# A change to a kernel

A Trainium2 kernel in Tile for eight cores. Each change is traced through the code before it is run; then its result is given, and at the end why.

## The inputs

From the reference program:

~~~python
kernel_name = 'mk_recurrent_d1_jaxref_r8_4fe92c'
~~~

The reference program's inputs, by name, type and shape, before any split over the cores:

~~~text
L0_attn_x: bfloat16 [8, 512, 128]
L0_attn_uv_w: bfloat16 [128, 256]
L0_attn_o_w: bfloat16 [128, 128]
L0_attn_rpe_pos_w: bfloat16 [1, 32]
L0_attn_rpe_ln_w: bfloat16 [3, 32]
L0_attn_rpe_ln_b: bfloat16 [3, 32]
L0_attn_rpe_fc_w: bfloat16 [3, 32, 32]
L0_attn_rpe_out_ln_w: bfloat16 [32]
L0_attn_rpe_out_ln_b: bfloat16 [32]
L0_attn_rpe_out_w: bfloat16 [32, 128]
L0_ffn_W1: bfloat16 [8, 128, 512]
L0_ffn_b1: bfloat16 [8, 512]
L0_ffn_W2: bfloat16 [8, 512, 128]
L0_ffn_b2: bfloat16 [8, 128]
L0_ffn_Wr: bfloat16 [128, 8]
L0_ffn_br: bfloat16 [8]
L0_ffn_gamma: bfloat16 [128]
L0_ffn_beta: bfloat16 [128]
~~~

## The kernel

This version passes the check below.

~~~python
import ml_dtypes
import numpy as np
import concourse.bass as bass
from concourse import mybir
from concourse.libnrt import PhysicalAddress
from concourse.replica_groups import get_dma_mask_from_physical, logical_to_physical_core_id
F32 = mybir.dt.float32
BF = mybir.dt.bfloat16
U32 = mybir.dt.uint32
AF = mybir.ActivationFunctionType
ALU = mybir.AluOpType
AX = mybir.AxisListType
ET = mybir.EngineType
EPS = 1e-5
def input_shard_spec():
    return {"L0_attn_x": (("core_a", "core_b", "hbm"), None, None)}
def _tables():
    idx = (4 * np.arange(128)[None, :] + np.arange(4)[:, None]).reshape(-1)
    k = idx.astype(np.float64) + 0.5
    def cs(rows):
        ang = 2 * np.pi * np.outer(rows, k) / 1024.0
        t = np.stack([np.cos(ang), np.sin(ang)], 1)
        t = t.reshape(4, 128, 2, 512).transpose(1, 0, 2, 3)
        return np.ascontiguousarray(t).astype(ml_dtypes.bfloat16)
    half = cs(idx + 0.5)
    whole = cs(idx.astype(np.float64))
    whole = np.ascontiguousarray(whole.reshape(128, 4, 2, 2, 256).transpose(3, 0, 1, 2, 4))
    q = np.arange(128)
    pack = np.zeros((128, 64 + 24 + 8), np.float32)
    pack[:, :64] = np.eye(128).astype(ml_dtypes.bfloat16).view(np.float32)
    for r in range(8):
        p = 4 * q + r // 2
        pos = p if r % 2 == 0 else -(p + 1)
        pack[:, 64 + 3 * r] = pos
        pack[:, 65 + 3 * r] = pos.astype(np.float64) ** 2
        pack[:, 66 + 3 * r] = np.where(np.abs(pos) < 512, 0.99 ** np.abs(pos) / 1024.0, 0.0)
    pack[:, 88:96] = np.arange(8)[None, :]
    return half, whole, pack
def kernel(tc, ins, outs):
    nc = tc.nc
    out = outs[0]
    half_np, whole_np, pack_np = _tables()
    half_d = nc.inline_tensor(half_np, name="dft_half")
    whole_d = nc.inline_tensor(whole_np, name="dft_whole")
    pack_d = nc.inline_tensor(pack_np, name="const_pack")
    x = ins["L0_attn_x"]
    V, A, G, T, S = nc.vector, nc.scalar, nc.gpsimd, nc.tensor, nc.sync
    with (
        tc.sbuf_pool(name="sb", bufs=1) as sb,
        tc.psum_pool(name="ps", bufs=1) as ps,
        tc.manual_schedule(engines={ET.PE, ET.Activation, ET.DVE, ET.Pool, ET.SP}),
    ):
        def st_(shape, dt, name):
            return sb.tile(shape, dt, name=name)
        def pt(shape, dt, name, tag):
            return ps.tile(shape, dt, name=name, tag=tag)
        xt = st_([128, 4, 128], BF, "xt")
        S.dma_start(out=xt[:], in_=x[0].rearrange("(p c) d -> p c d", p=128))
        pack = st_([128, 96], F32, "pack")
        S.dma_start(out=pack[:], in_=pack_d[:, :])
        wrow = st_([128, 32], BF, "wrow")
        S.dma_start(out=wrow[:], in_=ins["L0_attn_rpe_pos_w"][:, :].to_broadcast([128, 32]))
        wr = st_([128, 8], BF, "wr")
        S.dma_start(out=wr[:], in_=ins["L0_ffn_Wr"][:, :])
        uvw = st_([128, 256], BF, "uvw")
        S.dma_start(out=uvw[:], in_=ins["L0_attn_uv_w"][:, :])
        whole = [st_([128, 4, 2, 256], BF, f"whole{i}") for i in range(2)]
        half = st_([128, 4, 2, 512], BF, "half")
        b1all = st_([128, 8, 4], BF, "b1all")
        S.dma_start(out=b1all[:], in_=ins["L0_ffn_b1"][:, :].rearrange("e (p c) -> p e c", c=4))
        for i in range(2):
            S.dma_start(out=whole[i][:], in_=whole_d[i])
        fcw = st_([32, 3, 32], BF, "fcw")
        A.dma_start(out=fcw[:], in_=ins["L0_attn_rpe_fc_w"][:, :, :].rearrange("l f g -> f l g"))
        roww = st_([32, 128], BF, "roww")
        A.dma_start(out=roww[:], in_=ins["L0_attn_rpe_out_w"][:, :])
        A.preload_act_table(AF.Sqrt)
        zero_row = st_([128, 512], BF, "zero_row")
        V.memset(zero_row[:], 0.0)
        br = st_([1, 8], BF, "br")
        G.dma_start(out=br[:], in_=ins["L0_ffn_br"][:].rearrange("(o e) -> o e", o=1))
        lnp = st_([32, 8], BF, "lnp")
        with nc.allow_non_contiguous_dma(reason="small"):
            G.dma_start(out=lnp[:, 0:3], in_=ins["L0_attn_rpe_ln_w"][:, :].rearrange("l f -> f l"))
            G.dma_start(out=lnp[:, 4:7], in_=ins["L0_attn_rpe_ln_b"][:, :].rearrange("l f -> f l"))
            G.dma_start(out=lnp[:, 3:4], in_=ins["L0_attn_rpe_out_ln_w"][:].rearrange("(f o) -> f o", o=1))
            G.dma_start(out=lnp[:, 7:8], in_=ins["L0_attn_rpe_out_ln_b"][:].rearrange("(f o) -> f o", o=1))
        mhalf = st_([128, 4], F32, "mhalf")
        G.memset(mhalf[:], -0.5)
        eps = st_([128, 1], F32, "eps")
        V.memset(eps[:], EPS)
        ones_bf = st_([128, 128], BF, "ones_bf")
        V.memset(ones_bf[:], 1.0)
        pid = V.partition_id()
        ident = pack[:, 0:64].bitcast(BF)
        iota8 = pack[:, 88:96]
        wu = pt([128, 512], F32, "wu", "b5")
        def fill(n, w=512):
            for _ in range(n):
                T.matmul(wu[:, 0:w], lhsT=zero_row[:, 0:128], rhs=zero_row[:, 0:w], start=True, stop=True)
        fill(9)
        cs_ps = pt([128, 8], F32, "cs_ps", "b6")
        T.matmul(cs_ps[:], lhsT=ones_bf[:], rhs=wr[:], start=True, stop=True)
        st = st_([128, 4, 6], F32, "st")
        mv = st_([128, 4, 2], F32, "mv")
        for c in range(4):
            V.bn_stats(st[:, c], xt[:, c])
        for c in range(4):
            V.bn_aggr(mv[:, c], st[:, c])
        sd = st_([128, 4], F32, "sd")
        A.activation(sd[:], mv[:, :, 1], AF.Sqrt, bias=eps[:, 0:1])
        A.preload_act_table(AF.Silu)
        tab = st_([128, 3], F32, "tab")
        V.tensor_copy(tab[:], pack[:, bass.ds(pid * 3 + 64, 3)])
        wst = st_([128, 6], F32, "wst")
        wmv = st_([128, 2], F32, "wmv")
        V.bn_stats(wst[:], wrow[:])
        fs = st_([32, 3], F32, "fs")
        V.reduce_sum(fs[:], fcw[:], axis=AX.X)
        V.bn_aggr(wmv[:], wst[:])
        rr = [st_([128, 1], F32, f"rr{i}") for i in range(4)]
        ve = [st_([128, 1], F32, f"ve{i}") for i in range(4)]
        rn = st_([128, 2, 4], F32, "rn")
        hl = st_([128, 2, 4], BF, "hl")
        V.reciprocal(rn[:, 0], sd[:])
        with nc.allow_low_precision(reason="high part; the low part holds the rest"):
            V.reciprocal(hl[:, 0], sd[:])
        V.tensor_scalar(ve[0][:], tab[:, 1:2], wmv[:, 1:2], EPS, ALU.mult, ALU.add)
        G.tensor_tensor(rr[0][:], ve[0][:], mhalf[:, 0:1], ALU.pow)
        V.tensor_sub(hl[:, 1], rn[:, 0], hl[:, 0])
        V.scalar_tensor_tensor(rn[:, 1], mv[:, :, 0], -1.0, rn[:, 0], ALU.mult, ALU.mult)
        m_ps = pt([128, 1], F32, "m_ps", "b7")
        for z in range(2):
            for c in range(4):
                T.matmul(m_ps[:], lhsT=xt[:, c], rhs=hl[:, z, c : c + 1], start=(z + c == 0), stop=(z + c == 4))
        wrc = st_([128, 8], F32, "wrc")
        V.tensor_scalar(wrc[:], wr[:], 1.0 / 512.0, None, ALU.mult)
        fn = st_([32, 3], F32, "fn")
        V.tensor_scalar(fn[:], fs[:], -1.0 / 32.0, None, ALU.mult)
        wrf = st_([128, 8], F32, "wrf")
        V.scalar_tensor_tensor(wrf[:], cs_ps[:], -1.0 / 65536.0, wrc[:], ALU.mult, ALU.add)
        wc = st_([128, 32], F32, "wc")
        hn = [st_([128, 32], BF, f"hn{i}") for i in range(4)]
        V.tensor_scalar(wc[:], wrow[:], wmv[:, 0:1], tab[:, 0:1], ALU.subtract, ALU.mult)
        fcc = st_([32, 3, 32], BF, "fcc")
        V.tensor_scalar(fcc[:, 0], fcw[:, 0], fn[:, 0:1], None, ALU.add)
        xn = st_([128, 4, 128], BF, "xn")
        def norm_v(c):
            V.tensor_scalar(xn[:, c], xt[:, c], rn[:, 0, c : c + 1], rn[:, 1, c : c + 1], ALU.mult, ALU.add)
        def norm_a(c):
            A.activation(xn[:, c], xt[:, c], AF.Identity, scale=rn[:, 0, c : c + 1], bias=rn[:, 1, c : c + 1])
        mb = st_([128, 1], F32, "mb")
        V.tensor_copy(mb[:], m_ps[:])
        fill(1)
        lg_ps = pt([128, 8], F32, "lg_ps", "b7")
        T.matmul(lg_ps[:], lhsT=mb[:].to_broadcast([128, 128]), rhs=wrf[:], start=True, stop=False)
        T.matmul(lg_ps[:], lhsT=ones_bf[0:1, :], rhs=br[:], start=False, stop=True)
        norm_v(0)
        norm_a(2)
        norm_a(3)
        V.tensor_scalar(hn[0][:], wc[:], rr[0][:, 0:1], None, ALU.mult)
        xnT_ps = pt([128, 4, 128], BF, "xnT_ps", "b1")
        hT0 = pt([32, 128], BF, "hT0", "b0")
        T.transpose(xnT_ps[:, 0], xn[:, 0], ident)
        T.transpose(hT0[:], hn[0][:], ident)
        T.transpose(xnT_ps[:, 2], xn[:, 2], ident)
        norm_v(1)
        ls = st_([128, 8], F32, "ls")
        V.max(ls[:], lg_ps[:])
        T.transpose(xnT_ps[:, 1], xn[:, 1], ident)
        lnf = st_([32, 8], F32, "lnf")
        V.tensor_copy(lnf[:], lnp[:])
        ix = st_([128, 8], U32, "ix")
        V.max_index(ix[:], ls[:], lg_ps[:])
        T.transpose(xnT_ps[:, 3], xn[:, 3], ident)
        fill(2)
        a = [st_([32, 128], BF, f"a{i}") for i in range(4)]
        A.activation(a[0][:], hT0[:], AF.Silu, scale=lnf[:, 0:1], bias=lnf[:, 4:5])
        w1 = [st_([128, 512], BF, f"w1_{k}") for k in range(2)]
        w2 = [st_([128, 4, 128], BF, f"w2_{k}") for k in range(2)]
        b2 = [st_([1, 128], BF, f"b2_{k}") for k in range(2)]
        ev = []
        for k in range(2):
            e = S.value_load(ix[0:1, k : k + 1], min_val=0, max_val=7)
            ev.append(e)
            S.dma_start(out=w1[k][:], in_=ins["L0_ffn_W1"][bass.ds(e, 1), :, :].rearrange("e d f -> (e d) f"))
        for k in range(2):
            S.dma_start(out=w2[k][:], in_=ins["L0_ffn_W2"][bass.ds(ev[k], 1), :, :].rearrange("e (p c) d -> (e p) c d", p=128))
        for k in range(2):
            S.dma_start(out=b2[k][:], in_=ins["L0_ffn_b2"][bass.ds(ev[k], 1), :])
        for i in range(2):
            S.dma_start(out=half[:, 2 * i : 2 * i + 2], in_=half_d[:, 2 * i : 2 * i + 2])
        ow = st_([128, 128], BF, "ow")
        S.dma_start(out=ow[:], in_=ins["L0_attn_o_w"][:, :])
        gam = st_([128, 128], BF, "gam")
        bet = st_([128, 128], BF, "bet")
        S.dma_start(out=gam[:], in_=ins["L0_ffn_gamma"][:].rearrange("(o e) -> o e", o=1).to_broadcast([128, 128]))
        S.dma_start(out=bet[:], in_=ins["L0_ffn_beta"][:].rearrange("(o e) -> o e", o=1).to_broadcast([128, 128]))
        xnT = st_([128, 4, 128], BF, "xnT")
        xnT_f = xnT[:].rearrange("d c t -> d (c t)")
        V.tensor_copy(xnT[:], xnT_ps[:])
        def rpe_mm(i):
            h = pt([128, 32], F32, f"h{i + 1}", "b0")
            T.matmul(h[:], lhsT=a[i][:], rhs=fcc[:, i], start=True, stop=True)
            return h
        scr = st_([128, 32], F32, "scr")
        hb = [st_([128, 32], F32, f"hb{i}") for i in range(4)]
        def rpe_stat(i, h):
            V.tensor_copy(hb[i][:], h[:])
            V.tensor_tensor_reduce(scr[:], h[:], hb[i][:], 1.0 / 32.0, EPS, ALU.mult, ALU.add, ve[i][:])
            G.tensor_tensor(rr[i][:], ve[i][:], mhalf[:, 0:1], ALU.pow)
        def rpe_norm(i):
            V.tensor_scalar(hn[i][:], hb[i][:], rr[i][:, 0:1], None, ALU.mult)
        def rpe_t(i, tag):
            t = pt([32, 128], BF, f"hT{i}{tag}", tag)
            T.transpose(t[:], hn[i][:], ident)
            return t
        def rpe_tanh(i, t, t2):
            th = st_([32, 128], F32, f"rth{i}")
            z = st_([32, 128], F32, f"rz{i}")
            V.tensor_scalar(z[:], t[:], lnf[:, i : i + 1], lnf[:, 4 + i : 5 + i], ALU.mult, ALU.add)
            A.activation(th[:], t2[:], AF.Tanh, scale=lnh[:, i : i + 1], bias=lnh[:, 4 + i : 5 + i])
            V.scalar_tensor_tensor(a[i][:], th[:], 1.0, z[:], ALU.add, ALU.mult)
        h1 = rpe_mm(0)
        rpe_stat(1, h1)
        v_ps = pt([128, 4, 128], F32, "v_ps", "b1")
        for c in range(4):
            T.matmul(v_ps[:, c], lhsT=xnT[:, c], rhs=uvw[:, 128:256], start=True, stop=True)
        u_ps = pt([128, 512], F32, "u_ps", "b2")
        T.matmul(u_ps[:], lhsT=uvw[:, 0:128], rhs=xnT_f, start=True, stop=True)
        fill(1)
        v = st_([128, 4, 128], BF, "v")
        uT = st_([128, 512], BF, "uT")
        A.activation(v[:], v_ps[:], AF.Silu)
        vp = [pt([128, 2, 2, 128], F32, f"vp{i}", f"b{3 + i}") for i in range(2)]
        vh = [st_([128, 2, 2, 128], BF, f"vh{i}") for i in range(2)]
        vs = [st_([128, 2, 2, 128], BF, f"vs{i}") for i in range(2)]
        def vfwd(i, kc):
            for t in range(2):
                for c in range(4):
                    T.matmul(vp[i][:, t, kc], lhsT=whole[i][:, c, t, kc * 128 : kc * 128 + 128], rhs=v[:, c], start=(c == 0), stop=(c == 3))
        nmax = st_([128, 1], F32, "nmax")
        V.tensor_scalar(nmax[:], ls[:, 0:1], -0.5, None, ALU.mult)
        lnh = st_([32, 8], F32, "lnh")
        V.tensor_scalar(lnh[:], lnf[:], 0.5, None, ALU.mult)
        ixf = st_([128, 2], F32, "ixf")
        V.tensor_copy(ixf[:], ix[:, 0:2])
        V.tensor_scalar(fcc[:, 1], fcw[:, 1], fn[:, 1:2], None, ALU.add)
        oh = st_([128, 2, 8], F32, "oh")
        V.tensor_tensor(oh[:], ixf[:].unsqueeze(2).to_broadcast([128, 2, 8]), iota8.unsqueeze(1).to_broadcast([128, 2, 8]), ALU.is_equal)
        rpe_norm(1)
        V.tensor_scalar(fcc[:, 2], fcw[:, 2], fn[:, 2:3], 0.5, ALU.add, ALU.mult)
        t1 = rpe_t(1, "b0")
        A.activation(a[1][:], t1[:], AF.Silu, scale=lnf[:, 1:2], bias=lnf[:, 5:6])
        vfwd(0, 0)
        b1m = st_([128, 2, 4, 8], F32, "b1m")
        b1s = st_([128, 2, 4], F32, "b1s")
        b1v = b1all[:].rearrange("p e c -> p c e")
        for k in range(2):
            V.tensor_tensor(b1m[:, k], b1v, oh[:, k].unsqueeze(1).to_broadcast([128, 4, 8]), ALU.mult)
        V.reduce_sum(b1s[:], b1m[:], axis=AX.X)
        h2 = rpe_mm(1)
        rt = st_([128, 8], F32, "rt")
        A.activation(rt[:], ls[:], AF.Tanh, scale=0.5, bias=nmax[:, 0:1])
        A.activation(uT[:], u_ps[:], AF.Silu)
        A.preload_act_table(AF.Gelu)
        rpe_stat(2, h2)
        vfwd(0, 1)
        vfwd(1, 0)
        vfwd(1, 1)
        ra = st_([128, 8], F32, "ra")
        V.tensor_scalar(ra[:], rt[:], -1.0, 1.0, ALU.mult, ALU.add)
        rq = st_([128, 8], F32, "rq")
        V.reciprocal(rq[:], ra[:])
        zs = st_([128, 1], F32, "zs")
        V.reduce_sum(zs[:], rq[:], axis=AX.X)
        rpe_norm(2)
        zz = st_([128, 1], F32, "zz")
        V.tensor_scalar(zz[:], zs[:], -4.0, None, ALU.add)
        rz = st_([128, 1], F32, "rz")
        V.reciprocal(rz[:], zz[:])
        g_ps = pt([128, 4, 128], F32, "g_ps", "b7")
        T.matmul(g_ps[:].rearrange("p c d -> p (c d)"), lhsT=zero_row[:, 0:128], rhs=zero_row[:], start=True, stop=False)
        t2 = rpe_t(2, "b0")
        t2b = rpe_t(2, "b1")
        for c in range(4):
            T.matmul(g_ps[:, c], lhsT=xnT[:, c], rhs=ident, start=False, stop=False)
        rpe_tanh(2, t2, t2b)
        dd = st_([128, 1], F32, "dd")
        V.tensor_scalar(dd[:], rq[:, 1:2], -1.0, rz[:, 0:1], ALU.add, ALU.mult)
        th = st_([128, 1], F32, "th")
        w2s = [st_([128, 4, 128], BF, f"w2s_{k}") for k in range(2)]
        hs = {}
        def up(k, f):
            h_ps = pt([128, 512], F32, f"hp_{k}_{f}", f"b{5 + f % 2}")
            T.matmul(h_ps[:], lhsT=w1[k][:].rearrange("d (p c) -> d c p", c=4)[:, f], rhs=xnT_f, start=True, stop=True)
            h = st_([128, 4, 128], BF, f"h_{k}_{f}")
            A.activation(h[:].rearrange("p c t -> p (c t)"), h_ps[:], AF.Gelu, bias=b1s[:, k, f : f + 1])
            hs[k, f] = h
        def down(k, f, stop=False):
            for c in range(4):
                T.matmul(g_ps[:, c], lhsT=hs[k, f][:, c], rhs=w2s[k][:, f], start=False, stop=stop and c == 3)
        up(0, 0)
        A.activation(th[:], dd[:], AF.Tanh, scale=0.5)
        up(0, 1)
        h3 = rpe_mm(2)
        rpe_stat(3, h3)
        tw = st_([128, 2], F32, "tw")
        V.tensor_scalar(tw[:, 0:1], th[:], -0.5, 0.5, ALU.mult, ALU.add)
        V.tensor_scalar(tw[:, 1:2], th[:], 0.5, 0.5, ALU.mult, ALU.add)
        V.tensor_scalar(w2s[0][:], w2[0][:], tw[:, 0:1], None, ALU.mult)
        rpe_norm(3)
        up(0, 2)
        down(0, 0)
        up(0, 3)
        t3 = rpe_t(3, "b0")
        t3b = rpe_t(3, "b1")
        rpe_tanh(3, t3, t3b)
        down(0, 1)
        up(1, 0)
        down(0, 2)
        tt_ps = pt([128, 128], F32, "tt_ps", "b0")
        T.matmul(tt_ps[:], lhsT=a[3][:], rhs=roww[:], start=True, stop=True)
        tmine = st_([128, 128], BF, "tmine")
        V.tensor_scalar(tmine[:], tt_ps[:], tab[:, 2:3], None, ALU.mult)
        tall = st_([128, 8, 128], BF, "tall")
        with tc.collective(replica_groups=[list(range(8))], shared_outs=[tall[:]], sems=1) as cc:
            inc = cc.remote_dma_broadcast_einops(tall[:], tmine[:], remote_sem=cc.sems[0], repeat="R p f -> S p R f")
            cc.wait_inc(cc.sems[0], inc, acquire=[tall[:]])
        V.tensor_scalar(w2s[1][:], w2[1][:], tw[:, 1:2], None, ALU.mult)
        V.tensor_copy(vh[0][:], vp[0][:])
        V.tensor_copy(vh[1][:], vp[1][:])
        bt = st_([1, 128], F32, "bt")
        V.tensor_scalar(bt[:], b2[0][:], tw[0:1, 0:1], None, ALU.mult)
        for i in range(2):
            for t in range(2):
                V.tensor_copy(vs[i][:, t], vh[i][:, 1 - t])
        bc = st_([1, 128], BF, "bc")
        V.scalar_tensor_tensor(bc[:], b2[1][:], tw[0:1, 1:2], bt[:], ALU.mult, ALU.add)
        up(1, 1)
        down(0, 3)
        up(1, 2)
        down(1, 0)
        up(1, 3)
        down(1, 1)
        T.matmul(g_ps[:], lhsT=ones_bf[0:1, :], rhs=bc[:].unsqueeze(1).to_broadcast([1, 4, 128]), start=False, stop=False)
        down(1, 2)
        down(1, 3, stop=True)
        A.preload_act_table(AF.Silu)
        tv = tall[:].rearrange("p (c s) d -> p c s d", s=2)
        ceo = st_([128, 2, 4, 128], BF, "ceo")
        V.tensor_add(ceo[:, 0], tv[:, :, 0], tv[:, :, 1])
        V.tensor_sub(ceo[:, 1], tv[:, :, 0], tv[:, :, 1])
        ap_ = [pt([128, 2, 2, 128], F32, f"ap{i}", f"b{1 + i}") for i in range(2)]
        ah = [st_([128, 2, 2, 128], BF, f"ah{i}") for i in range(2)]
        for i in range(2):
            for t in range(2):
                for kc in range(2):
                    kk = 2 * i + kc
                    for c in range(4):
                        T.matmul(ap_[i][:, t, kc], lhsT=half[:, c, t, kk * 128 : kk * 128 + 128], rhs=ceo[:, t, c], start=(c == 0), stop=(c == 3))
        gst = st_([128, 4, 6], F32, "gst")
        gmv = st_([128, 4, 2], F32, "gmv")
        gr = st_([128, 4], F32, "gr")
        gv = st_([128, 4], F32, "gv")
        gnb = st_([128, 4], F32, "gnb")
        gn = st_([128, 4, 128], BF, "gn")
        gm = st_([128, 4, 128], BF, "gm")
        gb = st_([128, 4, 128], BF, "gb")
        gs = st_([128, 4, 128], BF, "gs")
        for j in range(2):
            w = slice(2 * j, 2 * j + 2)
            for c in (2 * j, 2 * j + 1):
                V.bn_stats(gst[:, c], g_ps[:, c])
            for c in (2 * j, 2 * j + 1):
                V.bn_aggr(gmv[:, c], gst[:, c])
            V.tensor_scalar(gv[:, w], gmv[:, w, 1], EPS, None, ALU.add)
            G.tensor_tensor(gr[:, w], gv[:, w], mhalf[:, 0:2], ALU.pow)
        yh = [st_([128, 2, 2, 128], BF, f"yh{i}") for i in range(2)]
        y_ps = [pt([128, 256], F32, f"y_ps{j}", f"b{3 + j}") for j in range(2)]
        def products(i):
            P = st_([128, 2, 2, 128], BF, f"P{i}")
            Q = st_([128, 2, 2, 128], BF, f"Q{i}")
            V.tensor_mul(P[:], vh[i][:], ah[i][:])
            V.tensor_mul(Q[:], vs[i][:], ah[i][:])
            V.tensor_sub(yh[i][:, 0], P[:, 0], P[:, 1])
            V.tensor_add(yh[i][:, 1], Q[:, 0], Q[:, 1])
        def inverse(i, j):
            for t in range(2):
                for kc in range(2):
                    T.matmul(y_ps[j][:], lhsT=yh[i][:, t, kc], rhs=half[:, 2 * i + kc, t, 256 * j : 256 * j + 256], start=(i + kc + t == 0), stop=(i + kc + t == 3))
        def gate(j):
            w = slice(2 * j, 2 * j + 2)
            for c in (2 * j, 2 * j + 1):
                A.activation(gn[:, c], g_ps[:, c], AF.Identity, scale=gr[:, c : c + 1], bias=gnb[:, c : c + 1])
            G.tensor_mul(gm[:, w], gn[:, w], gam[:].unsqueeze(1).to_broadcast([128, 2, 128]))
            G.tensor_add(gb[:, w], gm[:, w], bet[:].unsqueeze(1).to_broadcast([128, 2, 128]))
        A.copy(ah[0][:], ap_[0][:])
        products(0)
        V.scalar_tensor_tensor(gnb[:], gmv[:, :, 0], -1.0, gr[:], ALU.mult, ALU.mult)
        A.copy(ah[1][:], ap_[1][:])
        gate(0)
        gate(1)
        for j in range(2):
            A.activation(gs[:, 2 * j : 2 * j + 2], gb[:, 2 * j : 2 * j + 2], AF.Silu)
        inverse(0, 0)
        inverse(0, 1)
        products(1)
        inverse(1, 0)
        inverse(1, 1)
        zT = [st_([128, 256], BF, f"zT{j}") for j in range(2)]
        o = [st_([128, 2, 128], BF, f"o{j}") for j in range(2)]
        sg = [st_([128, 2, 128], BF, f"sg{j}") for j in range(2)]
        sp = [pt([128, 2, 128], F32, f"s_ps{j}", f"b{5 + j}") for j in range(2)]
        V.tensor_mul(zT[0][:], y_ps[0][:], uT[:, 0:256])
        V.tensor_mul(zT[1][:], y_ps[1][:], uT[:, 256:512])
        for j in range(2):
            for c in range(2):
                T.matmul(sp[j][:, c], lhsT=zT[j][:, c * 128 : c * 128 + 128], rhs=ow[:], start=True, stop=True)
        V.tensor_mul(sg[0][:], sp[0][:], gs[:, 0:2])
        V.tensor_mul(sg[1][:], sp[1][:], gs[:, 2:4])
        for j in range(2):
            V.tensor_add(o[j][:], sg[j][:], xt[:, 2 * j : 2 * j + 2])
        oall = [st_([128, 8, 256], BF, f"oall{j}") for j in range(2)]
        groups = [(1, 2, 3), (4, 5, 6, 7)]
        with tc.collective(replica_groups=[list(range(8))], shared_outs=[oall[0][:], oall[1][:]], sems=4) as cc:
            for arm in tc.SwitchCoreId([ET.Pool, ET.SP], n=256):
                base = arm.logical - arm.logical % 8
                rank = arm.logical % 8
                phys = [logical_to_physical_core_id(base + r, arm.node_id_4, trn_type="TRN2") for r in range(8)]
                masks = [get_dma_mask_from_physical(p, phys[0]) for p in phys]
                dst = PhysicalAddress.from_phys(phys[0])
                of = [o[j][:].rearrange("p c d -> p (c d)") for j in range(2)]
                if rank == 0:
                    cc.wait_entry_barrier(synchronizes=[oall[0][:], oall[1][:]])
                    for j in range(2):
                        S.dma_start(out=out[0].rearrange("(p c) d -> p (c d)", p=128)[:, 256 * j : 256 * j + 256], in_=of[j])
                        for q, rs in enumerate(groups):
                            cc.wait_inc(cc.sems[2 * j + q], sum(bin(masks[r]).count("1") for r in rs), acquire=[oall[j][:, rs[0] : rs[-1] + 1]])
                            S.dma_start(
                                out=out[rs[0] : rs[-1] + 1].rearrange("r (p c) d -> p r (c d)", p=128)[:, :, 256 * j : 256 * j + 256],
                                in_=oall[j][:, rs[0] : rs[-1] + 1],
                            )
                else:
                    q = 0 if rank < 4 else 1
                    for j in range(2):
                        cc.remote_dma(oall[j][:, rank], of[j], remote_sem=cc.sems[2 * j + q], pid=dst.pnc, routing_id=arm.pa.rid, dma_engine_mask=masks[rank])
~~~

## The check

Each version is built for the chip and then run in the instruction-level simulator with its race detector on. The run must end, and the outputs must be finite and agree with the reference within bounds. A version can fail by a data race, a semaphore race, a deadlock, NaN or inf, wrong values, a read of memory that it has not written, or a refusal by the build. The simulator fills memory that was never written with NaN and refuses most reads of bytes that still belong to an earlier tile. Tile gives a tile its slot at its first write; tiles of one tag take their slots in the order in which the code first writes them, while other ready work may be reordered; a deadlock over slots is found when the kernel is built. The race detector takes semaphore waits and drains, with what follows from them, as order. Queue order serves between TensorE's matmuls and transposes, except in the row-tile case below; on another engine it does not order a compute instruction's write after an earlier compute instruction's read, whatever the distance. It also counts as data races, when nothing orders them, two engines on one PSUM bank and 32-partition quadrant, reads included; two matmuls from different row tiles of one tiling mode into one bank and quadrant; and two Pool instructions in which different Q7 cores both read or both write the same 16 partitions, the cores being counted from each operand's start partition. A wait on an engine's compute instruction covers its earlier compute instructions. Most reads of SBUF or PSUM bytes last written under another tensor's name are refused, padding included.

## Change 1, to the kernel above

~~~diff
--- before.py
+++ after.py
@@ -232,6 +232,24 @@
         v = st_([128, 4, 128], BF, "v")
         uT = st_([128, 512], BF, "uT")
         A.activation(v[:], v_ps[:], AF.Silu)
+        A.activation(uT[:], u_ps[:], AF.Silu)
+        w2s = [st_([128, 4, 128], BF, f"w2s_{k}") for k in range(2)]
+        b1s = st_([128, 2, 4], F32, "b1s")
+        hs = {}
+        def up_mm(k, f):
+            h_ps = pt([128, 512], F32, f"hp_{k}_{f}", f"b{5 + f % 2}")
+            T.matmul(h_ps[:], lhsT=w1[k][:].rearrange("d (p c) -> d c p", c=4)[:, f], rhs=xnT_f, start=True, stop=True)
+            hs[k, f] = h_ps
+        def up_act(k, f):
+            h = st_([128, 4, 128], BF, f"h_{k}_{f}")
+            A.activation(h[:].rearrange("p c t -> p (c t)"), hs[k, f][:], AF.Gelu, bias=b1s[:, k, f : f + 1])
+            hs[k, f] = h
+        def up(k, f):
+            up_mm(k, f)
+            up_act(k, f)
+        def down(k, f, stop=False):
+            for c in range(4):
+                T.matmul(g_ps[:, c], lhsT=hs[k, f][:, c], rhs=w2s[k][:, f], start=False, stop=stop and c == 3)
         vp = [pt([128, 2, 2, 128], F32, f"vp{i}", f"b{3 + i}") for i in range(2)]
         vh = [st_([128, 2, 2, 128], BF, f"vh{i}") for i in range(2)]
         vs = [st_([128, 2, 2, 128], BF, f"vs{i}") for i in range(2)]
@@ -254,7 +272,6 @@
         A.activation(a[1][:], t1[:], AF.Silu, scale=lnf[:, 1:2], bias=lnf[:, 5:6])
         vfwd(0, 0)
         b1m = st_([128, 2, 4, 8], F32, "b1m")
-        b1s = st_([128, 2, 4], F32, "b1s")
         b1v = b1all[:].rearrange("p e c -> p c e")
         for k in range(2):
             V.tensor_tensor(b1m[:, k], b1v, oh[:, k].unsqueeze(1).to_broadcast([128, 4, 8]), ALU.mult)
@@ -262,12 +279,11 @@
         h2 = rpe_mm(1)
         rt = st_([128, 8], F32, "rt")
         A.activation(rt[:], ls[:], AF.Tanh, scale=0.5, bias=nmax[:, 0:1])
-        A.activation(uT[:], u_ps[:], AF.Silu)
         A.preload_act_table(AF.Gelu)
         rpe_stat(2, h2)
         vfwd(0, 1)
         vfwd(1, 0)
-        vfwd(1, 1)
+        up_mm(0, 0)
         ra = st_([128, 8], F32, "ra")
         V.tensor_scalar(ra[:], rt[:], -1.0, 1.0, ALU.mult, ALU.add)
         rq = st_([128, 8], F32, "rq")
@@ -279,64 +295,54 @@
         V.tensor_scalar(zz[:], zs[:], -4.0, None, ALU.add)
         rz = st_([128, 1], F32, "rz")
         V.reciprocal(rz[:], zz[:])
-        g_ps = pt([128, 4, 128], F32, "g_ps", "b7")
-        T.matmul(g_ps[:].rearrange("p c d -> p (c d)"), lhsT=zero_row[:, 0:128], rhs=zero_row[:], start=True, stop=False)
+        up_act(0, 0)
         t2 = rpe_t(2, "b0")
         t2b = rpe_t(2, "b1")
-        for c in range(4):
-            T.matmul(g_ps[:, c], lhsT=xnT[:, c], rhs=ident, start=False, stop=False)
+        vfwd(1, 1)
         rpe_tanh(2, t2, t2b)
+        g_ps = pt([128, 4, 128], F32, "g_ps", "b7")
         dd = st_([128, 1], F32, "dd")
         V.tensor_scalar(dd[:], rq[:, 1:2], -1.0, rz[:, 0:1], ALU.add, ALU.mult)
         th = st_([128, 1], F32, "th")
-        w2s = [st_([128, 4, 128], BF, f"w2s_{k}") for k in range(2)]
-        hs = {}
-        def up(k, f):
-            h_ps = pt([128, 512], F32, f"hp_{k}_{f}", f"b{5 + f % 2}")
-            T.matmul(h_ps[:], lhsT=w1[k][:].rearrange("d (p c) -> d c p", c=4)[:, f], rhs=xnT_f, start=True, stop=True)
-            h = st_([128, 4, 128], BF, f"h_{k}_{f}")
-            A.activation(h[:].rearrange("p c t -> p (c t)"), h_ps[:], AF.Gelu, bias=b1s[:, k, f : f + 1])
-            hs[k, f] = h
-        def down(k, f, stop=False):
-            for c in range(4):
-                T.matmul(g_ps[:, c], lhsT=hs[k, f][:, c], rhs=w2s[k][:, f], start=False, stop=stop and c == 3)
-        up(0, 0)
+        T.matmul(g_ps[:].rearrange("p c d -> p (c d)"), lhsT=zero_row[:, 0:128], rhs=zero_row[:], start=True, stop=False)
         A.activation(th[:], dd[:], AF.Tanh, scale=0.5)
         up(0, 1)
         h3 = rpe_mm(2)
         rpe_stat(3, h3)
+        for c in range(4):
+            T.matmul(g_ps[:, c], lhsT=xnT[:, c], rhs=ident, start=False, stop=False)
         tw = st_([128, 2], F32, "tw")
         V.tensor_scalar(tw[:, 0:1], th[:], -0.5, 0.5, ALU.mult, ALU.add)
         V.tensor_scalar(tw[:, 1:2], th[:], 0.5, 0.5, ALU.mult, ALU.add)
         V.tensor_scalar(w2s[0][:], w2[0][:], tw[:, 0:1], None, ALU.mult)
+        bt = st_([1, 128], F32, "bt")
+        V.tensor_scalar(bt[:], b2[0][:], tw[0:1, 0:1], None, ALU.mult)
         rpe_norm(3)
         up(0, 2)
         down(0, 0)
         up(0, 3)
         t3 = rpe_t(3, "b0")
         t3b = rpe_t(3, "b1")
+        bc = st_([1, 128], BF, "bc")
+        V.scalar_tensor_tensor(bc[:], b2[1][:], tw[0:1, 1:2], bt[:], ALU.mult, ALU.add)
         rpe_tanh(3, t3, t3b)
         down(0, 1)
         up(1, 0)
         down(0, 2)
         tt_ps = pt([128, 128], F32, "tt_ps", "b0")
         T.matmul(tt_ps[:], lhsT=a[3][:], rhs=roww[:], start=True, stop=True)
+        V.tensor_scalar(w2s[1][:], w2[1][:], tw[:, 1:2], None, ALU.mult)
         tmine = st_([128, 128], BF, "tmine")
         V.tensor_scalar(tmine[:], tt_ps[:], tab[:, 2:3], None, ALU.mult)
         tall = st_([128, 8, 128], BF, "tall")
         with tc.collective(replica_groups=[list(range(8))], shared_outs=[tall[:]], sems=1) as cc:
             inc = cc.remote_dma_broadcast_einops(tall[:], tmine[:], remote_sem=cc.sems[0], repeat="R p f -> S p R f")
             cc.wait_inc(cc.sems[0], inc, acquire=[tall[:]])
-        V.tensor_scalar(w2s[1][:], w2[1][:], tw[:, 1:2], None, ALU.mult)
         V.tensor_copy(vh[0][:], vp[0][:])
         V.tensor_copy(vh[1][:], vp[1][:])
-        bt = st_([1, 128], F32, "bt")
-        V.tensor_scalar(bt[:], b2[0][:], tw[0:1, 0:1], None, ALU.mult)
         for i in range(2):
             for t in range(2):
                 V.tensor_copy(vs[i][:, t], vh[i][:, 1 - t])
-        bc = st_([1, 128], BF, "bc")
-        V.scalar_tensor_tensor(bc[:], b2[1][:], tw[0:1, 1:2], bt[:], ALU.mult, ALU.add)
         up(1, 1)
         down(0, 3)
         up(1, 2)
@@ -393,16 +399,18 @@
             w = slice(2 * j, 2 * j + 2)
             for c in (2 * j, 2 * j + 1):
                 A.activation(gn[:, c], g_ps[:, c], AF.Identity, scale=gr[:, c : c + 1], bias=gnb[:, c : c + 1])
-            G.tensor_mul(gm[:, w], gn[:, w], gam[:].unsqueeze(1).to_broadcast([128, 2, 128]))
-            G.tensor_add(gb[:, w], gm[:, w], bet[:].unsqueeze(1).to_broadcast([128, 2, 128]))
+        def affine(E, j):
+            w = slice(2 * j, 2 * j + 2)
+            E.tensor_mul(gm[:, w], gn[:, w], gam[:].unsqueeze(1).to_broadcast([128, 2, 128]))
+            E.tensor_add(gb[:, w], gm[:, w], bet[:].unsqueeze(1).to_broadcast([128, 2, 128]))
         A.copy(ah[0][:], ap_[0][:])
         products(0)
         V.scalar_tensor_tensor(gnb[:], gmv[:, :, 0], -1.0, gr[:], ALU.mult, ALU.mult)
         A.copy(ah[1][:], ap_[1][:])
         gate(0)
+        affine(G, 0)
         gate(1)
-        for j in range(2):
-            A.activation(gs[:, 2 * j : 2 * j + 2], gb[:, 2 * j : 2 * j + 2], AF.Silu)
+        A.activation(gs[:, 0:2], gb[:, 0:2], AF.Silu)
         inverse(0, 0)
         inverse(0, 1)
         products(1)
@@ -412,14 +420,15 @@
         o = [st_([128, 2, 128], BF, f"o{j}") for j in range(2)]
         sg = [st_([128, 2, 128], BF, f"sg{j}") for j in range(2)]
         sp = [pt([128, 2, 128], F32, f"s_ps{j}", f"b{5 + j}") for j in range(2)]
+        affine(V, 1)
+        A.activation(gs[:, 2:4], gb[:, 2:4], AF.Silu)
         V.tensor_mul(zT[0][:], y_ps[0][:], uT[:, 0:256])
         V.tensor_mul(zT[1][:], y_ps[1][:], uT[:, 256:512])
         for j in range(2):
             for c in range(2):
                 T.matmul(sp[j][:, c], lhsT=zT[j][:, c * 128 : c * 128 + 128], rhs=ow[:], start=True, stop=True)
-        V.tensor_mul(sg[0][:], sp[0][:], gs[:, 0:2])
-        V.tensor_mul(sg[1][:], sp[1][:], gs[:, 2:4])
         for j in range(2):
+            V.tensor_mul(sg[j][:], sp[j][:], gs[:, 2 * j : 2 * j + 2])
             V.tensor_add(o[j][:], sg[j][:], xt[:, 2 * j : 2 * j + 2])
         oall = [st_([128, 8, 256], BF, f"oall{j}") for j in range(2)]
         groups = [(1, 2, 3), (4, 5, 6, 7)]
~~~

### Trace

1. The diff, hunk by hunk.
- H1: `uT` activation moves up, just after `v`. `w2s`, `b1s`, `hs` and `down` are defined earlier. `up` is split into `up_mm` (bank tag b5 or b6) and `up_act`.
- H2: the later `b1s` allocation goes.
- H3: the old `uT` activation goes; `vfwd(1, 1)` (tag b4) gives its place to `up_mm(0, 0)` (b5).
- H4: `up_act(0, 0)` comes before `t2`; `vfwd(1, 1)` follows `t2b`; the `g_ps` opener (b7) follows that; the identity matmuls follow `rpe_stat(3, h3)`. `bt`, `bc` and `w2s[1]` move up.
- H5: `gate` loses its Pool part to `affine(E, j)`: j=0 on Pool, j=1 on Vector, the latter after `products(1)`. The loop over the two Silus of `gs` is taken apart, and the second now follows `affine(V, 1)`.
- H6: `sg[j]` and `o[j]` alternate.

2. Names. `down` refers to `g_ps`, assigned later. It is a local of `kernel` read through a closure, and the first call, `down(0, 0)`, follows `g_ps = pt(...)`. `up_act` reads `hs[k, f]` as the PSUM tile and then overwrites it with the SBUF tile. For (0,0), `up_mm` stores, `up_act` replaces, and `down(0, 0)` gets the SBUF tile. For (0,1) through (1,3), `up` does both in order. `th` inside `rpe_tanh` is a separate local. `bt`, `bc`, `w2s` and `b1s` each appear once in the result. No tile is added, so no space sum is needed.

3. Moved `uT`. The Scalar order becomes a[0], v, uT, a[1], rt. `u_ps` is written on TensorE before `t1`, and the write needs only `uvw` and `xnT`. Could Scalar wait on `u_ps` while TensorE waits on Scalar before reaching it? TensorE before `u_ps` needs a[0] (for h1), which stands ahead in Scalar's queue, and `xnT`, which Vector copies. Nothing there needs uT or a[1]. Closed by the position of the `u_ps` matmul before `rpe_t(1, "b0")`.

4. Tag b5. Members by first write: wu, hp_0_0, hp_0_2, hp_1_0, hp_1_2, s_ps0. Is any `fill` left after `up_mm(0, 0)`? The fills are 9, 1, 2 and 1, the last right after `u_ps`. `up_mm(0, 0)` follows `vfwd(1, 0)`, so wu is finished. hp_0_2 needs the Gelu read of hp_0_0, which now sits on Scalar before the Tanh of stage 2. b6: cs_ps (read by `wrf` early), hp_0_1, hp_0_3, hp_1_1, hp_1_3, s_ps1, in unchanged order. Closed.

5. `up_act(0, 0)` reads `b1s`. Its writer `V.reduce_sum(b1s[:], ...)` is emitted before `h2 = rpe_mm(1)`, hence before the read in code, so Tile sees a write followed by a read. Vector reaches that sum after `rpe_norm(1)`, which waits on Pool's `rr[1]`, itself fed by h1. None of it needs Scalar's Gelu. `w1[0]` is loaded by SP once `ix` is known, and `ix` comes from Vector early. Closed.

6. Stage 2 order.
- TensorE: h2, vfwd(0,1), vfwd(1,0), hp_0_0, t2 (b0), t2b (b1), vfwd(1,1), g_ps opener, hp_0_1, h3, identities.
- Scalar: rt, Gelu h_0_0, tanh 2, th, Gelu h_0_1.
- Vector: stat 2, ra, rq, zs, norm 2, zz, rz, z, a[2], dd, stat 3, tw.

t2 needs h2's Vector reads and hn[2]; the `rq` chain on that path needs `rt`, which precedes the Gelu. t2b needs `v_ps` read, done by the v activation. tanh 2 needs t2b, and Scalar's Gelu ahead of it needs only hp_0_0, which is earlier on TensorE. `a[2]` needs tanh 2. h3 needs a[2] and z's read of t2; vfwd(1,1), the opener and hp_0_1 ahead of it need no later Vector work. `th` needs dd, which follows a[2]; a[2] needs tanh 2, ahead of `th`. No edge points backward, so no cycle.

7. Split `vp[1]` groups. vfwd(1,0) runs (t=0, kc=0) and (t=1, kc=0), each c=0..3 with start at c=0 and stop at c=3. vfwd(1,1) later runs the kc=1 groups. Does the later `start` damage the finished sums? The Trainium skill's PSUM page says `first_mm` clears the written bits over the bank but not the data. The kc=0 groups are complete and receive no more adds. The matmuls in between go to b5, b0 and b1. `vh[1]` is copied after all four groups and y_ps1 takes b4 later still. Closed by `stop=(c == 3)`.

8. `g_ps`. Tag b7: m_ps, lg_ps, g_ps. `lg_ps` is last read by `V.max_index`, long before. The opener with start=True covers 128 partitions and 512 columns with zeros; the identities, the downs and the bias matmul all use start=False and follow it on TensorE. `down(0, 0)` comes after the identities in code, and addition does not care. All columns have their bits set by the opener. The same page says matmuls start and complete in program order. No second `start` reaches b7. Closed.

9. `bt`, `bc`, `w2s[1]`. `bt` reads `b2[0]` (SP DMA emitted earlier) and `tw[0:1, 0:1]`, written just above. `bc` reads `b2[1]`, `tw[0:1, 1:2]` and `bt`, all at partition 0. `w2s[1]` reads `w2[1]` and `tw[:, 1:2]`. Could Vector waiting for those DMAs hold up something SP needs? SP's `value_load` needs only `ix`, and SP's later loads write tiles that nobody has used before. `tt_ps` needs a[3], ahead of `w2s[1]` on Vector. `down(1, 0)` reads `w2s[1]` far later. Closed.

10. Stage 3. `rpe_norm(3)` needs Pool. TensorE runs hp_0_2, down(0,0) (h_0_0 and `w2s[0]`, both earlier on their queues), hp_0_3 (b6 needs Gelu h_0_1 done), t3, t3b. `bc` on Vector precedes z and a[3] and waits on none of these. The collective still sends `tmine` and acquires `tall`, with no semaphore or count changed.

11. `affine`. Pool's j=0 writes `gm[:, 0:2]` and `gb[:, 0:2]`; Vector's j=1 writes columns 2:4, so the bytes are disjoint. Scalar order: ah0, ah1, gn0..gn3, gs[0:2], gs[2:4]. Vector order: products(0), gnb, products(1), affine 1, zT0, zT1, sg0, o0, sg1, o1. `gn` needs gnb, earlier on Vector. affine 1 needs gn2 and gn3, which stand before the `gs[0:2]` wait on Pool. `gs[2:4]` needs affine 1, and sg1 needs that Silu. `ah1` needs only TensorE. No cycle. Pool's `tensor_mul` then `tensor_add` both start at partition 0, so each Q7 core keeps its own 16 partitions. All operands are in SBUF, legal for both engines, and every Vector pair starts in quadrant 0, so the two-input hang condition does not arise. The read of `gm` after its write on one engine is an ordinary tracked tile dependence. `gam` and `bet` are loaded by SP beforehand. Closed.

12. Tail. sg0 reads s_ps0 in b5 while TensorE may write s_ps1 in b6: different banks. The add of `o[0]` stands before sg1 in Vector's queue; the send still reads both after their writers. The s_ps matmuls need both zT tiles, emitted ahead of the sg operations. Closed.

13. Weighing. The riskiest new accesses are hp_0_0 in b5, closed by the last `fill(1)` standing before it, and the Vector/Scalar exchange around `affine(V, 1)`, closed by gn2 and gn3 preceding both Silus on Scalar. The arithmetic is unchanged apart from the engine that applies gamma and beta. No fault was met, so the forecast is a pass.

Verdict before the run: it passes the check (chance of passing: 90 in 100).

### Result

The version passed the check.

## Why change 1 passed

A near version read memory that it had not written, or went out of bounds:

~~~text
concourse.bass_interp.WorkerFailure: Worker process crashed during simulation: 1 (exit code 1), 2 (exit code 1), 3 (exit code 1), 4 (exit code 1), 5 (exit code 1), 6 (exit code 1), 7 (exit code 1), 8 (exit code 1)
Worker 1 raised RuntimeError: Attempt to read data for sbuf tensor gb_556 (id: 121) accessed memory that's uninitialized
(The other workers' errors are in this exception's `raised`, and on stderr.)
~~~

From that version to this one:

~~~diff
--- before.py
+++ after.py
@@ -411,6 +411,5 @@
         affine(G, 0)
         gate(1)
-        for j in range(2):
-            A.activation(gs[:, 2 * j : 2 * j + 2], gb[:, 2 * j : 2 * j + 2], AF.Silu)
+        A.activation(gs[:, 0:2], gb[:, 0:2], AF.Silu)
         inverse(0, 0)
         inverse(0, 1)
@@ -423,4 +422,5 @@
         sp = [pt([128, 2, 128], F32, f"s_ps{j}", f"b{5 + j}") for j in range(2)]
         affine(V, 1)
+        A.activation(gs[:, 2:4], gb[:, 2:4], AF.Silu)
         V.tensor_mul(zT[0][:], y_ps[0][:], uT[:, 0:256])
         V.tensor_mul(zT[1][:], y_ps[1][:], uT[:, 256:512])
~~~

The place that could most easily break is `gb`, whose two halves now come from different engines at different points of the code. `affine(G, 0)` writes `gb[:, 0:2]` before `A.activation(gs[:, 0:2], gb[:, 0:2], AF.Silu)`. `affine(V, 1)`, which writes `gb[:, 2:4]`, stands in the code only after `products(1)` and the inverse matmuls, and `A.activation(gs[:, 2:4], gb[:, 2:4], AF.Silu)` stands directly after it.

The near version kept the loop over both halves right after `gate(1)`. There its j=1 pass read `gb[:, 2:4]` before any line had written it. Tile takes dependencies from the order in which the code traces accesses, so a read traced before its write gets no wait on it. All eight workers crashed, and the one error printed, Worker 1's, says "Attempt to read data for sbuf tensor gb_556" and "uninitialized"; it does not print the columns, but 2:4 is the only half that no earlier line writes. The rule comes from the code's order and the message.

The rest holds too. `gn` columns 2 and 3 precede both Silus on Scalar, so Vector's affine never waits on a Silu. `b1s` is written by `V.reduce_sum` before `up_act(0, 0)` reads it. In b4 `vfwd(1, 0)` has finished its sums before `vfwd(1, 1)` starts, and a start clears bits, not data.

On a chip. No chip run of this version is shown, and a pass in the simulator leaves that open.

The trace in hindsight. The forecast was right. Step 11 decided it: it put `affine 1` ahead of `gs[2:4]` and found no cycle, which is the order that the near version broke. It treated the pair mainly as a deadlock question and did not say outright that `gb[:, 2:4]` has no writer before `affine(V, 1)`. Checked against the code, the steps hold but for one clause: step 6 says that Scalar's first Gelu needs only hp_0_0, though it also reads `b1s`, which step 5 had already closed. The result settles the doubts over the shared banks b4 and b5, the early `b1s` read and the late `g_ps` opener, for the simulator only.

To carry over. When a helper that wrote a tile's parts is split and one call moves later in the code, check for each part that every read of it still stands after the call that writes it.
